# A change to a kernel

A Trainium2 kernel in raw Bass. Each change is traced through the code before it is run; then its result is given, and at the end why.

## The inputs

The reference program's inputs, by name, type and shape:

~~~text
L0_attn_x: float32 [16, 512, 128]
L0_attn_Wq: float32 [1024, 128]
L0_attn_Wk: float32 [256, 128]
L0_attn_Wv: float32 [256, 128]
L0_attn_Wo: float32 [128, 1024]
L0_attn_qA: float32 [8, 128]
L0_attn_qB: float32 [1024, 8]
L0_attn_kA: float32 [8, 128]
L0_attn_kB: float32 [256, 8]
L0_attn_vA: float32 [8, 128]
L0_attn_vB: float32 [256, 8]
L0_attn_oA: float32 [8, 1024]
L0_attn_oB: float32 [128, 8]
L0_ffn_router_w: float32 [128, 64]
L0_ffn_router_b: float32 [64]
L0_ffn_w1: float32 [64, 128, 32]
L0_ffn_b1: float32 [64, 32]
L0_ffn_w2: float32 [64, 32, 128]
L0_ffn_b2: float32 [64, 128]
L0_ffn_sw1: float32 [2, 128, 256]
L0_ffn_sb1: float32 [2, 256]
L0_ffn_sw2: float32 [2, 256, 128]
L0_ffn_sb2: float32 [2, 128]
~~~

## The kernel

This version passes the check below. Parts that the changes do not touch are left out, as marked.

~~~python
from contextlib import ExitStack
import concourse.bass as bass
from concourse import mybir
F32 = mybir.dt.float32
F32R = mybir.dt.float32r
ALU = mybir.AluOpType
ACT = mybir.ActivationFunctionType
AX_X = mybir.AxisListType.X
P = 128
NQ, NKV, HD, RANK = 16, 4, 64, 8
HALF = HD // 2
NE, EH, TOPK = 64, 32, 8
ES, HS = 2, 256
EPS = 1e-5
LORA_SCALE = 16 / RANK
QK_SCALE = HD ** -0.5
class Batch:
    def __init__(self, const, reg=None):
        self.const, self.reg = const, reg
        self.parity = const % 2
    def plus(self, n):
        return Batch(self.const + n, self.reg)
    def index(self):
        return self.const if self.reg is None else self.reg * 2 + self.const
    def nth(self, per_batch, k):
        base = self.const * per_batch + k
        return base if self.reg is None else self.reg * (2 * per_batch) + base
    def has(self, per_batch, k):
        return self.const * per_batch + k > 0
def attention_block(nc, ctx, args, x1_dram):
    x, Wq, Wk, Wv, Wo, qA, qB, kA, kB, vA, vB, oA, oB, cos_t, sin_t, ident_d, sel_d = args
    NB, S, D = x.shape
    TT = S // P
    UNITS = NQ * TT
    GROUPS = UNITS // 4
    PAIRS = NQ // 2
    QKV = (NQ + 2 * NKV) * HD
    OCH = QKV // P
    PROJ = TT * (QKV // 512)
    assert D == P and S == 512 and NB % 2 == 0 and NB >= 4
    def sb(name, shape, dt=F32):
        return ctx.enter_context(nc.sbuf_tensor(name, shape, dt))
    def psum(name):
        return ctx.enter_context(nc.psum_tensor(name, [P, 512], F32))
    def sem(name):
        return ctx.enter_context(nc.semaphore(name))
# ... lines 47 to 64 left out
    INV_ROWS = 32 + NQ
# ... lines 66 to 131 left out
    def unit(u):
        g = u // 4
        pair, half = g // 2, g % 2
        qt = 2 * half + u % 4 // 2
        return pair * 2 + u % 2, qt
    assert UNITS % 3 == 1
    def bank_of(u):
        return ps_prep if u == UNITS - 1 else ps_scores[u % 3]
    def before_in_bank(u):
        return u - 4 if u < 3 else u - 3
    def tile_and_columns(n):
        return n // 3, (2, 0, 1)[n % 3]
# ... lines 144 to 149 left out
    JOBS = len(jobs)
    job_of = {job: j for j, job in enumerate(jobs)}
    assert max(job_at) < UNITS - 4
    PREP_PE = 1 + JOBS
    ATTEND_AT = {1: (0,), 2: (1,), 3: (2, 3)}
    PREP_STATS, PREP_NORM, PREP_X = 1, 5, 7
    POST_INV, POST_SCALE = 2, 3
    POST_PROJ = POST_SCALE + PAIRS
    POST_Y = POST_PROJ + PAIRS
    POST_NORM = [POST_Y + 6 + 2 * t for t in range(TT)]
    POST_SUM = POST_NORM[-1] + 2
    PER_POST_PE = 1 + PAIRS + 1
    def lora_of(o):
        return 0 if o < 8 else 1 if o < 10 else 2
# ... lines 164 to 166 left out
    def slots(eng, slot):
        slot(Batch(0), first=True, left=NB - 1)
        slot(Batch(1), left=NB - 2)
        if NB > 4:
            with eng.Fori(0, NB // 2 - 2) as i:
                slot(Batch(2, i), left=2)
                slot(Batch(3, i), left=2)
        slot(Batch(NB - 2), left=1)
        slot(Batch(NB - 1), left=0)
    @block.sync
    def _(sp):
# ... lines 178 to 193 left out
        def load_x(c):
            sp.wait_ge(prep_dve, c.nth(1, 0))
            sp.dma_start(x_in[:], x_tiles[:, bass.ds(c.index() * TT, TT), :]).then_inc(x_loaded, 16)
        def store_x1(a):
            sp.wait_ge(x1_done, a.nth(1, 1))
            sp.dma_start(x1_tiles[:, bass.ds(a.index() * TT, TT), :], x1[:]).then_inc(x1_stored, 16)
        def load_x_again(a):
            if a.has(1, 0):
                sp.wait_ge(x1_done, a.nth(1, 0))
            sp.dma_start(x_again[:], x_tiles[:, bass.ds(a.index() * TT, TT), :]).then_inc(x_again_loaded, 16)
        def slot(b, left=0, first=False):
            if left >= 2:
                load_x(b.plus(2))
            if not first:
                load_x_again(b.plus(-1))
                store_x1(b.plus(-1))
# ... lines 210 to 214 left out
    @block.gpsimd
    def _(pool):
        nc.gpsimd.memset(minus_half[:], -0.5)
        nc.gpsimd.memset(eps[:], EPS).then_inc(ready_pool, 1)
        pool.wait_ge(ready_pool, 1)
        def rstd_of(which, b, stat, done, chain_value):
            pool.wait_ge(stat, b.nth(1, 1))
            nc.gpsimd.tensor_tensor(rstd[:, which, :], mean_var[:, which, :, 1], eps[:], ALU.add).then_inc(pool_chain, 1)
            pool.wait_ge(pool_chain, chain_value)
            nc.gpsimd.tensor_tensor(rstd[:, which, :], rstd[:, which, :], minus_half[:], ALU.pow).then_inc(done, 1)
        def rotate(c, n):
            heads = 8 if tile_and_columns(n)[1] < 2 else NKV
            c4 = rope_c[n % 2][:, 0:heads * HD].rearrange("p (h e i) -> p h e i", e=2, i=HALF)
            s4 = rope_s[n % 2][:, 0:heads * HD].rearrange("p (h e i) -> p h e i", e=2, i=HALF)
            pool.wait_ge(roped, c.nth(PROJ, n + 1))
            nc.gpsimd.tensor_tensor(c4[:, :, 0, :], c4[:, :, 0, :], s4[:, :, 1, :], ALU.subtract)
            nc.gpsimd.tensor_tensor(c4[:, :, 1, :], c4[:, :, 1, :], s4[:, :, 0, :], ALU.add).then_inc(rope_sum, 1)
        def slot(b, left=0, first=False):
            if left:
                rstd_of(0, b.plus(1), prep_stat, prep_rstd, 2 if first else b.nth(2, 1))
            for n in range(PROJ):
                if left:
                    rotate(b.plus(1), n)
                if n == 3 and not first:
                    rstd_of(1, b.plus(-1), post_stat, post_rstd, b.nth(2, 2 if left else 1))
# ... lines 240 to 244 left out
    @block.scalar
    def _(act):
        act.wait_ge(set_pe, 1)
        nc.scalar.activation(lora_b[:, 0:4, :], ps_scores[0][0:RANK, :], ACT.Copy, scale=LORA_SCALE)
        nc.scalar.activation(lora_b[:, 4:8, :], ps_scores[1][0:RANK, :], ACT.Copy, scale=LORA_SCALE)
        nc.scalar.activation(lora_b[:, 8:12, :], ps_scores[2][0:RANK, :], ACT.Copy, scale=LORA_SCALE)
        nc.scalar.activation(lora_b[:, 12, :], ps_turned[0][0:RANK, 0:P], ACT.Copy, scale=LORA_SCALE).then_inc(set_act, 1)
        act.wait_ge(set_pe, 2)
        for n in range(3):
            for c0, c1, is_v in ((0, 512, False),) if n < 2 else ((0, 256, False), (256, 512, True)):
# ... lines 255 to 259 left out
        ins.then_inc(set_act, 1)
        act.wait_ge(set_pe, 3)
        nc.scalar.activation(wo_t[:, 0:4, :], ps_turned[1][:].rearrange("p (c d) -> p c d", c=4), ACT.Copy)
        nc.scalar.activation(wo_t[:, 4:8, :], ps_out[:].rearrange("p (c d) -> p c d", c=4), ACT.Copy).then_inc(set_act, 1)
        def x_hi(c):
            act.wait_ge(prep_pe, c.nth(PREP_PE, 1))
            nc.scalar.activation(xt_hi[:], ps_prep[:], ACT.Copy).then_inc(xt_hi_done, 1)
        def stack_hi(c, j, n):
            tt, col = tile_and_columns(n)
            cols = slice(tt * P, tt * P + P)
            act.wait_ge(prep_pe, c.nth(PREP_PE, 1 + j + 1))
            for s in range(2):
                rows = slice(s * HD, s * HD + HD)
# ... lines 273 to 280 left out
        def exp(b, u):
            head, qt = unit(u)
            act.wait_ge(maxed, b.nth(UNITS, u + 1))
            if b.has(UNITS, u - 3):
                act.wait_ge(turned, b.nth(UNITS, u - 3))
            nc.scalar.activation(probs[:, u % 4, :], bank_of(u)[:], ACT.Exp,
                                 bias=neg_max[:, u % 4:u % 4 + 1],
                                 accum_out=sums[b.parity][:, qt, head:head + 1]).then_inc(exped, 1)
        def copy_turned(b, u):
            g = u // 4
            act.wait_ge(turned, b.nth(UNITS, u + 1))
            if u % 4 == 0 and b.has(GROUPS, g - 1):
                act.wait_ge(attended, b.nth(GROUPS, g - 1))
            qo = u % 4 // 2 * P
            nc.scalar.activation(probs_t[g % 2][:, u % 2, :, qo:qo + P],
                                 ps_turned[u % 2][:].rearrange("p (k q) -> p k q", k=4), ACT.Copy).then_inc(turned_out, 1)
        def copy_out(b, pair):
            act.wait_ge(attended, b.nth(GROUPS, 2 * pair + 2))
            if b.has(PAIRS, pair + 1 - PAIRS):
                act.wait_ge(projected, b.nth(PAIRS, pair + 1 - PAIRS))
            nc.scalar.activation(o_t[:, pair, :], ps_out[:], ACT.Copy).then_inc(o_copied, 1)
        def inverse_hi(a):
            act.wait_ge(post_pe, a.nth(PER_POST_PE, 1))
            nc.scalar.activation(inv_split[0:NQ, :], ps_post[0:NQ, :], ACT.Copy).then_inc(inv_hi_done, 1)
        def copy_y(a):
            act.wait_ge(projected, a.nth(PAIRS, PAIRS))
            nc.scalar.activation(y_t[:], ps_post[:], ACT.Copy).then_inc(y_copied, 1)
        def slot(b, left=0, first=False):
            for u in range(UNITS):
                if u % 8 == 4 and (u >= 12 or not first):
                    copy_out(b if u >= 12 else b.plus(-1), (u // 8 - 1) % PAIRS)
                if u + 2 < UNITS:
                    exp(b, u + 2)
                elif left:
                    exp(b.plus(1), u + 2 - UNITS)
                copy_turned(b, u)
                if not first and u == POST_INV:
                    inverse_hi(b.plus(-1))
                if not first and u == POST_Y:
                    copy_y(b.plus(-1))
                if left and u == PREP_X:
                    x_hi(b.plus(1))
                if left and u in job_at:
                    j, job = job_at[u]
                    if job[0] == "turn":
                        stack_hi(b.plus(1), j, job[1])
# ... lines 327 to 330 left out
        exp(Batch(0), 1)
        slots(act, slot)
        copy_out(Batch(NB - 1), PAIRS - 1)
        inverse_hi(Batch(NB - 1))
        copy_y(Batch(NB - 1))
    @block.vector
    def _(dve):
# ... lines 338 to 345 left out
        def variance(which, src, stat):
            for t in range(TT):
                nc.vector.bn_stats(stats[:, which, t, :], src[:, t, :])
            dve.drain()
            for t in range(TT):
                last = nc.vector.bn_aggr(mean_var[:, which, t, :], stats[:, which, t, :])
            last.then_inc(stat, 1)
        def normalise(which, out, src, t):
            return nc.vector.tensor_scalar(out[:, t, :], src[:, t, :], mean_var[:, which, t, 0:1], rstd[:, which, t:t + 1],
                                           ALU.subtract, ALU.mult)
        def norm_x(c):
            dve.wait_ge(x_loaded, c.nth(16, 16))
            variance(0, x_in, prep_stat)
        def norm_x_out(c):
            dve.wait_ge(prep_rstd, c.nth(1, 1))
            if c.has(PREP_PE, 1 - PREP_PE):
                dve.wait_ge(prep_pe, c.nth(PREP_PE, 1 - PREP_PE))
            for t in range(TT):
                last = normalise(0, x_norm, x_in, t)
            last.then_inc(prep_dve, 1)
        def x_lo(c):
            dve.wait_ge(xt_hi_done, c.nth(1, 1))
            nc.vector.tensor_tensor(xt_lo[:], ps_prep[:], xt_hi[:].bitcast(F32), ALU.subtract).then_inc(prep_free, 1)
        def rope_products(c, j, n):
# ... lines 370 to 374 left out
            sn = sin_sb[:, tt, :].unsqueeze(1).to_broadcast([P, width // HALF, HALF])
            nc.vector.tensor_tensor(rope_c[r][:, 0:width].rearrange("p (h i) -> p h i", i=HALF), src, cs, ALU.mult)
            if col == 2:
                if c.has(GROUPS, -GROUPS):
                    dve.wait_ge(attended, c.nth(GROUPS, -GROUPS))
                nc.vector.tensor_copy(v_sb[c.parity][:, tt, :], ps_prep[:, width:512])
            nc.vector.tensor_tensor(rope_s[r][:, 0:width].rearrange("p (h i) -> p h i", i=HALF), src, sn,
                                    ALU.mult).then_inc(roped, 1)
        def stack_lo(c, n):
            tt, col = tile_and_columns(n)
# ... lines 385 to 398 left out
        def do_job(c, j, job):
            if job[0] == "proj":
                rope_products(c, j, job[1])
            else:
                stack_lo(c, job[1])
        def maxima(b, u):
            dve.wait_ge(scored, b.nth(UNITS, u + 1))
            if b.has(UNITS, u - 3):
                dve.wait_ge(exped, b.nth(UNITS, u - 3))
            nc.vector.reduce_max(neg_max[:, u % 4:u % 4 + 1], bank_of(u)[:], AX_X, negate=True).then_inc(maxed, 1)
        def inverse(a):
            dve.wait_ge(exped, a.nth(UNITS, UNITS))
            if a.has(PER_POST_PE, 1 - PER_POST_PE):
                dve.wait_ge(post_pe, a.nth(PER_POST_PE, 1 - PER_POST_PE))
            nc.vector.reciprocal(inv_sum[:], sums[a.parity][:]).then_inc(inv_done, 1)
        def inverse_lo(a):
            dve.wait_ge(inv_hi_done, a.nth(1, 1))
            nc.vector.tensor_tensor(inv_split[32:32 + NQ, :], ps_post[0:NQ, :], inv_split[0:NQ, :].bitcast(F32), ALU.subtract).then_inc(inv_lo_done, 1)
        def scale_out(a, pair):
            dve.wait_ge(post_pe, a.nth(PER_POST_PE, 2 + pair))
            dve.wait_ge(o_copied, a.nth(PAIRS, pair + 1))
            nc.vector.tensor_tensor(o_t[:, pair, :], o_t[:, pair, :], ps_post[:], ALU.mult).then_inc(scaled, 1)
        def y_stats(a):
            dve.wait_ge(post_pe, a.nth(PER_POST_PE, PER_POST_PE))
            variance(1, ps_post[:].rearrange("p (t d) -> p t d", t=TT), post_stat)
        def y_norm(a, t):
            if t == 0:
                dve.wait_ge(post_rstd, a.nth(1, 1))
                if a.has(16, 0):
                    dve.wait_ge(x1_stored, a.nth(16, 0))
            normalise(1, x1, ps_post[:].rearrange("p (t d) -> p t d", t=TT), t).then_inc(post_dve, 1)
        def residual(a):
            dve.wait_ge(post_dve, a.nth(TT, TT))
            dve.wait_ge(x_again_loaded, a.nth(16, 16))
            nc.vector.tensor_tensor(x1[:], x1[:], x_again[:], ALU.add).then_inc(x1_done, 1)
        def slot(b, left=0, first=False):
            for u in range(UNITS):
                if u + 3 < UNITS:
                    maxima(b, u + 3)
                elif left:
                    maxima(b.plus(1), u + 3 - UNITS)
                if left and u == PREP_STATS:
                    norm_x(b.plus(1))
                if left and u == PREP_NORM:
                    norm_x_out(b.plus(1))
                if left and u == PREP_X:
                    x_lo(b.plus(1))
                if left and u in job_at:
                    do_job(b.plus(1), *job_at[u])
                if not first:
                    a = b.plus(-1)
                    if u == 0:
                        inverse(a)
                    if u == POST_INV:
                        inverse_lo(a)
                    if POST_SCALE <= u < POST_SCALE + PAIRS:
                        scale_out(a, u - POST_SCALE)
                    if u == POST_Y + 2:
                        y_stats(a)
                    if u in POST_NORM:
                        y_norm(a, POST_NORM.index(u))
                    if u == POST_SUM:
                        residual(a)
        c = Batch(0)
        norm_x(c)
        norm_x_out(c)
        x_lo(c)
# ... lines 466 to 480 left out
    def _(pe):
        mm, turn = nc.tensor.matmul, nc.tensor.transpose
        pe.wait_ge(const_loaded, 64)
        pe.wait_ge(w_loaded, 12 * 16)
# ... lines 485 to 488 left out
        for o in range(OCH):
            out = ps_scores[o // 4][:, o % 4 * P:(o % 4 + 1) * P]
            mm(out, w_raw[:, o, :], ident[:], start=True, stop=False)
            last = mm(out, lora_a[:, lora_of(o), :], lora_b[:, o, :], start=False, stop=True)
        last.then_inc(set_pe, 1)
        for o in range(PAIRS):
            out = (ps_turned[1], ps_out)[o // 4][:, o % 4 * P:(o % 4 + 1) * P]
            mm(out, wo_raw[:, o * P:(o + 1) * P], ident[:], start=True, stop=False)
            last = mm(out, oa_raw[:, o * P:(o + 1) * P], lora_b[:, OCH, :], start=False, stop=True)
        last.then_inc(set_pe, 1)
        pe.wait_ge(set_dve, 3)
        pe.wait_ge(set_act, 3)
        def turn_x(c):
            pe.wait_ge(prep_dve, c.nth(1, 1))
            if c.has(UNITS, -UNITS):
                pe.wait_ge(exped, c.nth(UNITS, -UNITS))
            elif c.has(PREP_PE, 0):
                pe.wait_ge(stacked, c.nth(PROJ, 0))
            for t in range(TT):
                last = turn(ps_prep[:, t * P:(t + 1) * P], x_norm[:, t, :], ident[:])
            last.then_inc(prep_pe, 1)
        def wait_prep_free(c, j):
            if j == 0:
                pe.wait_ge(prep_free, c.nth(1, 1))
            elif jobs[j - 1][0] == "proj":
                pe.wait_ge(roped, c.nth(PROJ, jobs[j - 1][1] + 1))
            else:
                pe.wait_ge(stacked, c.nth(PROJ, jobs[j - 1][1] + 1))
        def do_job(c, j, job):
# ... lines 518 to 520 left out
            if job[0] == "proj":
                rows, cols = slice(tt * P, tt * P + P), slice(col * 512, col * 512 + 512)
                mm(ps_prep[:], xt_hi[:, rows], wqkv_hi[:, cols], start=True, stop=False)
                mm(ps_prep[:], xt_hi[:, rows], wqkv_lo[:, cols], start=False, stop=False)
                mm(ps_prep[:], xt_lo[:, rows], wqkv_hi[:, cols], start=False, stop=True).then_inc(prep_pe, 1)
            else:
                pe.wait_ge(rope_sum, c.nth(PROJ, n + 1))
# ... lines 528 to 530 left out
        def scores(b, u, left=1):
# ... lines 532 to 541 left out
            q = q_stack[b.parity][:, head, qt * P:(qt + 1) * P]
            mm(out[:], q, k_stack[b.parity][:, head // 4, 0, :], start=True, stop=False)
            mm(out[:], q, k_stack[b.parity][:, head // 4, 1, :], start=False, stop=True).then_inc(scored, 1)
        def turn_probs(b, u):
            pe.wait_ge(exped, b.nth(UNITS, u + 1))
            if b.has(UNITS, u - 1):
                pe.wait_ge(turned_out, b.nth(UNITS, u - 1))
            for k in range(4):
                last = turn(ps_turned[u % 2][:, k * P:(k + 1) * P], probs[:, u % 4, k * P:(k + 1) * P], ident[:])
            last.then_inc(turned, 1)
        def attend(b, g, k):
            pair, half = g // 2, g % 2
            if k == 0:
                pe.wait_ge(turned_out, b.nth(UNITS, 4 * g + 4))
                if half == 0 and b.has(PAIRS, pair):
                    pe.wait_ge(o_copied, b.nth(PAIRS, pair))
            for j in range(2):
                kv = (2 * pair + j) // 4
                last = mm(ps_out[HD * j:HD * j + HD, half * 256:half * 256 + 256],
                          v_sb[b.parity][:, k, kv * HD:(kv + 1) * HD], probs_t[g % 2][:, j, k, :],
                          start=(k == 0), stop=(k == 3))
            if k == 3:
                last.then_inc(attended, 1)
        def inverse_rows(a):
            pe.wait_ge(inv_done, a.nth(1, 1))
            if a.has(1, 0):
                pe.wait_ge(post_dve, a.nth(TT, 0))
            for t in range(TT):
                last = turn(ps_post[0:NQ, t * P:(t + 1) * P], inv_sum[:, t, :], ident[:])
            last.then_inc(post_pe, 1)
        def spread_inverse(a, pair):
            if pair == 0:
                pe.wait_ge(inv_lo_done, a.nth(1, 1))
            else:
                pe.wait_ge(scaled, a.nth(PAIRS, pair))
            mm(ps_post[:], sel[:, pair * P:(pair + 1) * P], inv_split[:], start=True, stop=True).then_inc(post_pe, 1)
        def project(a, pair):
            pe.wait_ge(scaled, a.nth(PAIRS, PAIRS))
            mm(ps_post[:], wo_t[:, pair, :], o_t[:, pair, :], start=(pair == 0), stop=(pair == PAIRS - 1)).then_inc(projected, 1)
        def turn_y(a):
            pe.wait_ge(y_copied, a.nth(1, 1))
            for t in range(TT):
                last = turn(ps_post[:, t * P:(t + 1) * P], y_t[:, t * P:(t + 1) * P], ident[:])
            last.then_inc(post_pe, 1)
        def slot(b, left=0, first=False):
            for u in range(UNITS):
                turn_probs(b, u)
                if u + 3 < UNITS:
                    scores(b, u + 3, left)
                elif left:
                    scores(b.plus(1), u + 3 - UNITS)
                if u >= 4 or not first:
                    for k in ATTEND_AT.get(u % 4, ()):
                        attend(b if u >= 4 else b.plus(-1), (u // 4 - 1) % GROUPS, k)
                if left and u == PREP_X - 1:
                    turn_x(b.plus(1))
                if left and u in job_at:
                    do_job(b.plus(1), *job_at[u])
                if not first:
                    a = b.plus(-1)
                    if u == POST_INV - 1:
                        inverse_rows(a)
                    if POST_SCALE <= u < POST_SCALE + PAIRS:
                        spread_inverse(a, u - POST_SCALE)
                    if POST_PROJ <= u < POST_PROJ + PAIRS:
                        project(a, u - POST_PROJ)
                    if u == POST_Y + 1:
                        turn_y(a)
# ... lines 610 to 612 left out
            do_job(c, j, job)
        for u in range(3):
            scores(c, u)
        slots(pe, slot)
        a = Batch(NB - 1)
        for k in range(4):
            attend(a, GROUPS - 1, k)
        inverse_rows(a)
        for pair in range(PAIRS):
            spread_inverse(a, pair)
        for pair in range(PAIRS):
            project(a, pair)
        turn_y(a)
def experts_block(nc, ctx, args, x1_dram, out):
    router_w, router_b, w1, b1, w2, b2, sw1, sb1, sw2, sb2, ident_d = args
    NB, S, D = x1_dram.shape
    TT = S // P
    EC = NE * EH // P
    EPC = P // EH
    SC = ES * HS // P
    CHUNKS = EC + SC
    assert D == P and CHUNKS % 4 == 0
    def sb(name, shape, dt=F32):
        return ctx.enter_context(nc.sbuf_tensor(name, shape, dt))
    def psum(name):
        return ctx.enter_context(nc.psum_tensor(name, [P, 512], F32))
    def sem(name):
        return ctx.enter_context(nc.semaphore(name))
    w1_sb = sb("w1_sb", [P, CHUNKS * P])
    w1_hi = sb("w1_hi", [P, CHUNKS * P], F32R)
    w1_lo = sb("w1_lo", [P, CHUNKS * P], F32R)
    w2_sb = sb("w2_sb", [P, CHUNKS, D])
    w2_hi = sb("w2_hi", [P, CHUNKS, D], F32R)
    w2_lo = sb("w2_lo", [P, CHUNKS, D], F32R)
    bias_rows = sb("bias_rows", [CHUNKS + ES, P])
    bias_cols = sb("bias_cols", [P, CHUNKS + ES])
    sb2_sum = sb("sb2_sum", [P, 1])
    b2_sb = sb("b2_sb", [P, D])
    b2_hi = sb("b2_hi", [P, D], F32R)
    b2_lo = sb("b2_lo", [P, D], F32R)
    router_sb = sb("router_sb", [P, NE])
    router_bias = sb("router_bias", [P, NE])
    spread_raw = sb("spread_raw", [P, EC * P])
    spread = sb("spread", [P, EC * P], F32R)
    ident2 = sb("ident2", [P, P])
    xe_in = sb("xe_in", [P, TT, D])
    xe_norm = sb("xe_norm", [P, TT, D])
    xe_t = sb("xe_t", [P, S])
    xe_hi = [sb(f"xe_hi{i}", [P, S], F32R) for i in range(2)]
    xe_lo = [sb(f"xe_lo{i}", [P, S], F32R) for i in range(2)]
    weight_t = [sb(f"weight_t{i}", [P, S], F32R) for i in range(2)]
    hidden = sb("hidden", [P, 4, S])
    gated = sb("gated", [P, 4, S])
    gated_hi = sb("gated_hi", [P, 4, S], F32R)
    gated_lo = sb("gated_lo", [P, 4, S], F32R)
    logits = sb("logits", [P, TT, NE])
    expo = sb("expo", [P, TT, NE])
    chosen = sb("chosen", [P, TT, NE])
    weights = sb("weights", [P, TT, NE])
    weight_split = sb("weight_split", [P, TT, 2, NE])
    top8 = sb("top8", [P, TT, TOPK])
    small = sb("small", [P, 5, TT])
    ye_t = sb("ye_t", [P, S])
    xe_again = sb("xe_again", [P, TT, D])
    out_sb = sb("out_sb", [P, TT, D])
    stats = sb("stats2", [P, 2, TT, 6])
    mean_var = sb("mean_var2", [P, 2, TT, 2])
    rstd = sb("rstd2", [P, 2, TT])
    minus_half = sb("minus_half2", [P, TT])
    eps = sb("eps2", [P, TT])
    ps_hidden = [psum(f"ps_hidden{i}") for i in range(2)]
    ps_weight = [psum(f"ps_weight{i}") for i in range(3)]
    ps_y = [psum(f"ps_y{i}") for i in range(2)]
    ps_prep = psum("ps_prep2")
    loaded_small = sem("loaded_small")
    loaded_w1 = sem("loaded_w1")
# ... lines 689 to 697 left out
    pool_chain2 = sem("pool_chain2")
    prep_pe2 = sem("prep_pe2")
    xe_copied = sem("xe_copied")
    split_dve = sem("split_dve")
    route_dve = sem("route_dve")
    route_exp = sem("route_exp")
    weight_ready = sem("weight_ready")
    up_done = sem("up_done")
    activated = sem("activated")
    weighted = sem("weighted")
    gated_hi_done = sem("gated_hi_done")
    gated_lo_done = sem("gated_lo_done")
    down_done = sem("down_done")
    ye_copied = sem("ye_copied")
    post_pe2 = sem("post_pe2")
    post_stat2 = sem("post_stat2")
    post_rstd2 = sem("post_rstd2")
    post_dve2 = sem("post_dve2")
    xe_again_loaded = sem("xe_again_loaded")
    out_done = sem("out_done")
    out_stored = sem("out_stored")
    N_STATS, N_OUT, N_TURN, N_SPLIT, R_LOGITS, R_SHIFT, R_EXP = 0, 2, 3, 4, 4, 5, 6
    R_PROBS, R_TOP, R_MATCH, R_PICK, R_WEIGH, R_LO, R_TURN, R_COPY = 8, 9, 10, 11, 12, 13, 14, 14
    Y_TURN, Y_STATS, Y_NORM, Y_SUM = 1, 3, 16, 18
    LEAD = 3
    PREP_PE = 3
    ROUTE = 11
    x1_tiles = x1_dram.rearrange("b (t p) d -> p (b t) d", p=P)
    out_tiles = out.rearrange("b (t p) d -> p (b t) d", p=P)
    block = ctx.enter_context(nc.Block())
    def slots(eng, slot):
        slot(Batch(0), first=True, left=NB - 1)
        slot(Batch(1), left=NB - 2)
        if NB > 4:
            with eng.Fori(0, NB // 2 - 2) as i:
                slot(Batch(2, i), left=2)
                slot(Batch(3, i), left=2)
        slot(Batch(NB - 2), left=1)
        slot(Batch(NB - 1), left=0)
    @block.sync
    def _(sp):
        sp.dma_start(xe_in[:], x1_tiles[:, 0:TT, :]).then_inc(xe_loaded, 16)
        sp.dma_start(ident2[:], ident_d).then_inc(loaded_small, 16)
        sp.dma_start(router_sb[:], router_w).then_inc(loaded_small, 16)
        sp.dma_start(router_bias[:], router_b.partition_broadcast(P)).then_inc(loaded_small, 16)
        sp.dma_start(bias_rows[0:EC, :], b1.rearrange("(c e) h -> c (e h)", e=EPC)).then_inc(loaded_small, 16)
        sp.dma_start(bias_rows[EC:CHUNKS, :], sb1.rearrange("e (c h) -> (e c) h", h=P)).then_inc(loaded_small, 16)
        sp.dma_start(bias_rows[CHUNKS:CHUNKS + ES, :], sb2).then_inc(loaded_small, 16)
        sp.dma_start(b2_sb[0:NE, :], b2).then_inc(loaded_small, 16)
        sp.dma_start(b2_sb[NE:2 * NE, :], b2).then_inc(loaded_small, 16)
        sp.dma_start(w1_sb[:, 0:EC * P].rearrange("d (e h) -> d e h", e=NE), w1.rearrange("e d h -> d e h")).then_inc(loaded_w1, 16)
        sp.dma_start(w1_sb[:, EC * P:CHUNKS * P].rearrange("d (e h) -> d e h", e=ES), sw1.rearrange("e d h -> d e h")).then_inc(loaded_w1, 16)
        sp.dma_start(w2_sb[:, 0:EC, :], w2.rearrange("(c e) h d -> (e h) c d", e=EPC)).then_inc(loaded_w2, 16)
        sp.dma_start(w2_sb[:, EC:CHUNKS, :], sw2.rearrange("e (c h) d -> h (e c) d", h=P)).then_inc(loaded_w2, 16)
        def load_x1(c):
            sp.wait_ge(norm_dve, c.nth(1, 0))
            sp.dma_start(xe_in[:], x1_tiles[:, bass.ds(c.index() * TT, TT), :]).then_inc(xe_loaded, 16)
        def load_again(a):
            if a.has(1, 0):
                sp.wait_ge(out_done, a.nth(1, 0))
            sp.dma_start(xe_again[:], x1_tiles[:, bass.ds(a.index() * TT, TT), :]).then_inc(xe_again_loaded, 16)
        def store(a):
            sp.wait_ge(out_done, a.nth(1, 1))
            sp.dma_start(out_tiles[:, bass.ds(a.index() * TT, TT), :], out_sb[:]).then_inc(out_stored, 16)
        def slot(b, left=0, first=False):
            if left >= 2:
                load_x1(b.plus(2))
            if not first:
                load_again(b.plus(-1))
                store(b.plus(-1))
        load_x1(Batch(1))
        slots(sp, slot)
        load_again(Batch(NB - 1))
        store(Batch(NB - 1))
        sp.wait_ge(out_stored, 16 * NB)
    @block.gpsimd
    def _(pool):
        nc.gpsimd.memset(minus_half[:], -0.5)
        nc.gpsimd.memset(eps[:], EPS)
        nc.gpsimd.memset(spread_raw[:], 0.0).then_inc(set_pool, 1)
        pool.wait_ge(set_pool, 1)
        view = spread_raw[:].rearrange("p (c e h) -> p c e h", c=EC, e=EPC)
        for half in range(2):
            nc.gpsimd.affine_select(out=view, in_=view, compare_op=ALU.not_equal, fill=1.0, base=-half * NE,
                                    pattern=[[-EPC, EC], [-1, EPC], [0, EH]], channel_multiplier=1).then_inc(set_pool, 1)
            pool.wait_ge(set_pool, 2 + half)
        def rstd_of(which, b, stat, done, chain_value):
            pool.wait_ge(stat, b.nth(1, 1))
            nc.gpsimd.tensor_tensor(rstd[:, which, :], mean_var[:, which, :, 1], eps[:], ALU.add).then_inc(pool_chain2, 1)
            pool.wait_ge(pool_chain2, chain_value)
            nc.gpsimd.tensor_tensor(rstd[:, which, :], rstd[:, which, :], minus_half[:], ALU.pow).then_inc(done, 1)
        def gate_lo(b, c):
            pool.wait_ge(gated_hi_done, b.nth(CHUNKS, c + 1))
            if b.has(CHUNKS, c - 3):
                pool.wait_ge(down_done, b.nth(CHUNKS, c - 3))
            nc.gpsimd.tensor_tensor(gated_lo[:, c % 4, :], gated[:, c % 4, :], gated_hi[:, c % 4, :].bitcast(F32),
                                    ALU.subtract).then_inc(gated_lo_done, 1)
        def slot(b, left=0, first=False):
            for c in range(CHUNKS):
                if c + LEAD < CHUNKS:
                    gate_lo(b, c + LEAD)
                elif left:
                    gate_lo(b.plus(1), c + LEAD - CHUNKS)
                if left and c == N_STATS:
                    rstd_of(0, b.plus(1), norm_stat, norm_rstd, 2 if first else b.nth(2, 1))
                if not first and c == Y_STATS:
                    rstd_of(1, b.plus(-1), post_stat2, post_rstd2, b.nth(2, 2 if left else 1))
        rstd_of(0, Batch(0), norm_stat, norm_rstd, 1)
        for c in range(LEAD):
            gate_lo(Batch(0), c)
        slots(pool, slot)
        rstd_of(1, Batch(NB - 1), post_stat2, post_rstd2, 2 * NB)
    @block.scalar
    def _(act):
        act.wait_ge(set_pe2, 1)
        nc.scalar.activation(bias_cols[:], ps_y[0][:, 0:CHUNKS + ES], ACT.Copy).then_inc(set_act2, 1)
        act.wait_ge(set_act2, 1)
        act.wait_ge(set_dve2, 1)
        def copy_x(c):
            act.wait_ge(prep_pe2, c.nth(PREP_PE, 1))
            if c.has(2, 0):
                act.wait_ge(split_dve, c.nth(2, 0))
            nc.scalar.activation(xe_t[:], ps_prep[:], ACT.Copy).then_inc(xe_copied, 1)
        def activate(b, c):
            act.wait_ge(up_done, b.nth(CHUNKS, c + 1))
            if c < EC:
                if b.has(EC, max(c - 3, 0)):
                    act.wait_ge(weighted, b.nth(EC, max(c - 3, 0)))
                dst = hidden
            else:
                act.wait_ge(gated_lo_done, b.nth(CHUNKS, c - 3))
                dst = gated
            nc.scalar.activation(dst[:, c % 4, :], ps_hidden[c % 2][:], ACT.Silu, bias=bias_cols[:, c:c + 1]).then_inc(activated, 1)
        def exponentials(c):
            act.wait_ge(route_dve, c.nth(ROUTE, 3))
            nc.scalar.activation(expo[:], logits[:], ACT.Exp).then_inc(route_exp, 1)
        def copy_y(b):
            act.wait_ge(down_done, b.nth(CHUNKS, CHUNKS))
            if b.has(1, 0):
                act.wait_ge(post_pe2, b.nth(1, 0))
            nc.scalar.activation(ye_t[:], ps_y[b.parity][:], ACT.Identity, bias=sb2_sum[:, 0:1]).then_inc(ye_copied, 1)
        def slot(b, left=0, first=False):
            for c in range(CHUNKS):
                if not first and c == 0:
                    copy_y(b.plus(-1))
                if c + LEAD < CHUNKS:
                    activate(b, c + LEAD)
                elif left:
                    activate(b.plus(1), c + LEAD - CHUNKS)
                if left and c == N_TURN:
                    copy_x(b.plus(1))
                if left and c == R_EXP:
                    exponentials(b.plus(1))
        copy_x(Batch(0))
        exponentials(Batch(0))
        for c in range(LEAD):
            activate(Batch(0), c)
        slots(act, slot)
        copy_y(Batch(NB - 1))
    @block.vector
    def _(dve):
        def variance(which, src, stat):
            for t in range(TT):
                nc.vector.bn_stats(stats[:, which, t, :], src[:, t, :])
            dve.drain()
            for t in range(TT):
                last = nc.vector.bn_aggr(mean_var[:, which, t, :], stats[:, which, t, :])
            last.then_inc(stat, 1)
        def normalise(which, out, src, t):
            return nc.vector.tensor_scalar(out[:, t, :], src[:, t, :], mean_var[:, which, t, 0:1], rstd[:, which, t:t + 1],
                                           ALU.subtract, ALU.mult)
        def norm_x(c):
            dve.wait_ge(xe_loaded, c.nth(16, 16))
            variance(0, xe_in, norm_stat)
        def norm_out(c):
            dve.wait_ge(norm_rstd, c.nth(1, 1))
            if c.has(PREP_PE, 1 - PREP_PE):
                dve.wait_ge(prep_pe2, c.nth(PREP_PE, 1 - PREP_PE))
            for t in range(TT):
                last = normalise(0, xe_norm, xe_in, t)
            last.then_inc(norm_dve, 1)
        def split_x(c):
            dve.wait_ge(xe_copied, c.nth(1, 1))
            if c.has(CHUNKS, -CHUNKS):
                dve.wait_ge(up_done, c.nth(CHUNKS, -CHUNKS))
            nc.vector.tensor_copy(xe_hi[c.parity][:], xe_t[:]).then_inc(split_dve, 1)
            dve.wait_ge(split_dve, c.nth(2, 1))
            nc.vector.tensor_tensor(xe_lo[c.parity][:], xe_t[:], xe_hi[c.parity][:].bitcast(F32), ALU.subtract).then_inc(split_dve, 1)
        def per_token(k):
            return small[:, k, :].unsqueeze(2).to_broadcast([P, TT, NE])
        def shift_logits(c):
            dve.wait_ge(prep_pe2, c.nth(PREP_PE, 2))
            bias = router_bias[:].unsqueeze(1).to_broadcast([P, TT, NE])
            nc.vector.tensor_tensor(logits[:], ps_prep[:, 0:TT * NE].rearrange("p (t e) -> p t e", t=TT), bias, ALU.add).then_inc(route_dve, 1)
            dve.wait_ge(route_dve, c.nth(ROUTE, 1))
            nc.vector.reduce_max(small[:, 0, :], logits[:], AX_X, negate=True).then_inc(route_dve, 1)
            dve.wait_ge(route_dve, c.nth(ROUTE, 2))
            nc.vector.tensor_tensor(logits[:], logits[:], per_token(0), ALU.add).then_inc(route_dve, 1)
        def probabilities(c):
            dve.wait_ge(route_exp, c.nth(1, 1))
            nc.vector.reduce_sum(small[:, 1, :], expo[:], AX_X).then_inc(route_dve, 1)
            dve.wait_ge(route_dve, c.nth(ROUTE, 4))
            nc.vector.reciprocal(small[:, 2, :], small[:, 1, :]).then_inc(route_dve, 1)
            dve.wait_ge(route_dve, c.nth(ROUTE, 5))
            nc.vector.tensor_tensor(expo[:], expo[:], per_token(2), ALU.mult).then_inc(route_dve, 1)
        def top(c):
            dve.drain()
            for t in range(TT):
                last = nc.vector.max(top8[:, t, :], expo[:, t, :])
            last.then_inc(route_dve, 1)
        def match(c):
            dve.wait_ge(route_dve, c.nth(ROUTE, 7))
            nc.vector.reduce_sum(small[:, 3, :], top8[:], AX_X)
            for t in range(TT):
                last = nc.vector.match_replace(chosen[:, t, :], top8[:, t, :], expo[:, t, :], -1.0)
            last.then_inc(route_dve, 1)
        def pick(c):
            dve.wait_ge(route_dve, c.nth(ROUTE, 8))
            nc.vector.scalar_tensor_tensor(weights[:], chosen[:], 0.0, expo[:], ALU.is_lt, ALU.mult)
            nc.vector.reciprocal(small[:, 4, :], small[:, 3, :]).then_inc(route_dve, 1)
        def weigh(c):
            dve.wait_ge(route_dve, c.nth(ROUTE, 9))
            nc.vector.tensor_tensor(weights[:], weights[:], per_token(4), ALU.mult).then_inc(route_dve, 1)
            dve.wait_ge(route_dve, c.nth(ROUTE, 10))
            if c.has(PREP_PE, 0):
                dve.wait_ge(prep_pe2, c.nth(PREP_PE, 0))
            nc.vector.tensor_copy(weight_split[:, :, 0, :].bitcast(F32R), weights[:]).then_inc(weight_ready, 1)
        def weigh_lo(c):
            dve.wait_ge(weight_ready, c.nth(2, 1))
            nc.vector.tensor_tensor(weight_split[:, :, 1, :], weights[:], weight_split[:, :, 0, :], ALU.subtract).then_inc(weight_ready, 1)
        def copy_weights(c):
            dve.wait_ge(prep_pe2, c.nth(PREP_PE, 3))
            if c.has(CHUNKS, -CHUNKS):
                dve.wait_ge(down_done, c.nth(CHUNKS, -CHUNKS))
            nc.vector.tensor_copy(weight_t[c.parity][:], ps_prep[:]).then_inc(route_dve, 1)
        def weigh_hidden(b, c):
            dve.wait_ge(activated, b.nth(CHUNKS, c + 1))
            if b.has(CHUNKS, c - 3):
                dve.wait_ge(gated_lo_done, b.nth(CHUNKS, c - 3))
            nc.vector.tensor_tensor(gated[:, c % 4, :], hidden[:, c % 4, :], ps_weight[c % 3][:], ALU.mult).then_inc(weighted, 1)
        def gate(b, c):
            if c < EC:
                weigh_hidden(b, c)
                dve.wait_ge(weighted, b.nth(EC, c + 1))
            else:
                dve.wait_ge(activated, b.nth(CHUNKS, c + 1))
            if b.has(CHUNKS, c - 3):
                dve.wait_ge(down_done, b.nth(CHUNKS, c - 3))
            nc.vector.tensor_copy(gated_hi[:, c % 4, :], gated[:, c % 4, :]).then_inc(gated_hi_done, 1)
        def y_stats(a):
            dve.wait_ge(post_pe2, a.nth(1, 1))
            variance(1, ps_y[a.parity][:].rearrange("p (t d) -> p t d", t=TT), post_stat2)
        def y_norm(a):
            dve.wait_ge(post_rstd2, a.nth(1, 1))
            if a.has(16, 0):
                dve.wait_ge(out_stored, a.nth(16, 0))
            for t in range(TT):
                last = normalise(1, out_sb, ps_y[a.parity][:].rearrange("p (t d) -> p t d", t=TT), t)
            last.then_inc(post_dve2, 1)
        def y_sum(a):
            dve.wait_ge(post_dve2, a.nth(1, 1))
            dve.wait_ge(xe_again_loaded, a.nth(16, 16))
            nc.vector.tensor_tensor(out_sb[:], out_sb[:], xe_again[:], ALU.add).then_inc(out_done, 1)
        ROUTER = {N_STATS: norm_x, N_OUT: norm_out, N_SPLIT: split_x, R_SHIFT: shift_logits, R_PROBS: probabilities,
                  R_TOP: top, R_MATCH: match, R_PICK: pick, R_WEIGH: weigh, R_LO: weigh_lo, R_COPY: copy_weights}
        def slot(b, left=0, first=False):
            for c in range(CHUNKS):
                if c + LEAD < CHUNKS:
                    gate(b, c + LEAD)
                elif left:
                    gate(b.plus(1), c + LEAD - CHUNKS)
                if left and c in ROUTER:
                    ROUTER[c](b.plus(1))
                if not first and c == Y_STATS:
                    y_stats(b.plus(-1))
                if not first and c == Y_NORM:
                    y_norm(b.plus(-1))
                if not first and c == Y_SUM:
                    y_sum(b.plus(-1))
        c = Batch(0)
        dve.wait_ge(loaded_small, 8 * 16)
        norm_x(c)
        norm_out(c)
        dve.wait_ge(set_act2, 1)
        nc.vector.tensor_tensor(sb2_sum[:], bias_cols[:, CHUNKS:CHUNKS + 1], bias_cols[:, CHUNKS + 1:CHUNKS + 2], ALU.add).then_inc(set_dve2, 1)
        nc.vector.tensor_copy(b2_hi[:], b2_sb[:]).then_inc(set_dve2, 1)
        dve.wait_ge(set_dve2, 2)
        nc.vector.tensor_tensor(b2_lo[:], b2_sb[:], b2_hi[:].bitcast(F32), ALU.subtract).then_inc(set_dve2, 1)
        split_x(c)
        shift_logits(c)
        probabilities(c)
        top(c)
        match(c)
        pick(c)
        weigh(c)
        weigh_lo(c)
        dve.wait_ge(loaded_w1, 32)
        nc.vector.tensor_copy(w1_hi[:], w1_sb[:]).then_inc(set_dve2, 1)
# ... lines 996 to 999 left out
        dve.wait_ge(loaded_w2, 32)
        nc.vector.tensor_copy(w2_hi[:], w2_sb[:]).then_inc(set_dve2, 1)
        dve.wait_ge(set_dve2, 7)
        nc.vector.tensor_tensor(w2_lo[:], w2_sb[:], w2_hi[:].bitcast(F32), ALU.subtract).then_inc(set_dve2, 1)
        copy_weights(c)
        for k in range(LEAD):
            gate(c, k)
        slots(dve, slot)
# ... lines 1008 to 1011 left out
    def _(pe):
        mm, turn = nc.tensor.matmul, nc.tensor.transpose
        def turn_x(c):
            pe.wait_ge(norm_dve, c.nth(1, 1))
            if c.has(ROUTE, 0):
                pe.wait_ge(route_dve, c.nth(ROUTE, 0))
            for t in range(TT):
                last = turn(ps_prep[:, t * P:(t + 1) * P], xe_norm[:, t, :], ident2[:])
            last.then_inc(prep_pe2, 1)
        def make_logits(c):
            pe.wait_ge(xe_copied, c.nth(1, 1))
            for t in range(TT):
                last = mm(ps_prep[:, t * NE:(t + 1) * NE], xe_t[:, t * P:(t + 1) * P], router_sb[:], start=True, stop=True)
            last.then_inc(prep_pe2, 1)
        def turn_weights(c):
            pe.wait_ge(weight_ready, c.nth(2, 2))
            for t in range(TT):
                last = turn(ps_prep[:, t * P:(t + 1) * P], weight_split[:, t, :, :].rearrange("p a e -> p (a e)"), ident2[:])
            last.then_inc(prep_pe2, 1)
        def up(b, c):
            if c == 0:
                pe.wait_ge(split_dve, b.nth(2, 2))
                pe.wait_ge(route_dve, b.nth(ROUTE, ROUTE))
            if b.has(CHUNKS, c - 1):
                pe.wait_ge(activated, b.nth(CHUNKS, c - 1))
            if c < EC:
                if b.has(EC, max(c - 2, 0)):
                    pe.wait_ge(weighted, b.nth(EC, max(c - 2, 0)))
                mm(ps_weight[c % 3][:], spread[:, c * P:(c + 1) * P], weight_t[b.parity][:], start=True, stop=True)
            cols = slice(c * P, (c + 1) * P)
            out = ps_hidden[c % 2][:]
            mm(out, w1_hi[:, cols], xe_hi[b.parity][:], start=True, stop=False)
            mm(out, w1_hi[:, cols], xe_lo[b.parity][:], start=False, stop=False)
            mm(out, w1_lo[:, cols], xe_hi[b.parity][:], start=False, stop=True).then_inc(up_done, 1)
        def down(b, c):
            out = ps_y[b.parity][:]
            if c == 0:
                if b.has(1, -1):
                    pe.wait_ge(post_dve2, b.nth(1, -1))
                mm(out, b2_hi[:], weight_t[b.parity][:], start=True, stop=False)
                mm(out, b2_lo[:], weight_t[b.parity][:], start=False, stop=False)
            pe.wait_ge(gated_hi_done, b.nth(CHUNKS, c + 1))
            mm(out, w2_hi[:, c, :], gated_hi[:, c % 4, :], start=False, stop=False)
            mm(out, w2_lo[:, c, :], gated_hi[:, c % 4, :], start=False, stop=False)
            pe.wait_ge(gated_lo_done, b.nth(CHUNKS, c + 1))
            mm(out, w2_hi[:, c, :], gated_lo[:, c % 4, :], start=False, stop=(c == CHUNKS - 1)).then_inc(down_done, 1)
        def turn_y(a):
            pe.wait_ge(ye_copied, a.nth(1, 1))
            for t in range(TT):
                last = turn(ps_y[a.parity][:, t * P:(t + 1) * P], ye_t[:, t * P:(t + 1) * P], ident2[:])
            last.then_inc(post_pe2, 1)
        def slot(b, left=0, first=False):
            for c in range(CHUNKS):
                down(b, c)
                if c + LEAD < CHUNKS:
                    up(b, c + LEAD)
                elif left:
                    up(b.plus(1), c + LEAD - CHUNKS)
                if left and c == N_TURN:
                    turn_x(b.plus(1))
                if left and c == R_LOGITS:
                    make_logits(b.plus(1))
                if left and c == R_TURN:
                    turn_weights(b.plus(1))
                if not first and c == Y_TURN:
                    turn_y(b.plus(-1))
        pe.wait_ge(loaded_small, 8 * 16)
# ... lines 1079 to 1083 left out
        pe.wait_ge(set_dve2, 6)
        for k in range(LEAD):
            up(c, k)
        pe.wait_ge(set_act2, 1)
# ... lines 1088 to 1090 left out
def layer_kernel(nc, x, Wq, Wk, Wv, Wo, qA, qB, kA, kB, vA, vB, oA, oB, router_w, router_b,
                 w1, b1, w2, b2, sw1, sb1, sw2, sb2, cos_t, sin_t, ident_d, sel_d, out):
    x1_dram = nc.dram_tensor("x_after_attention", x.shape, F32, kind="Internal").ap()
    with ExitStack() as ctx:
        attention_block(nc, ctx, (x, Wq, Wk, Wv, Wo, qA, qB, kA, kB, vA, vB, oA, oB, cos_t, sin_t, ident_d, sel_d), x1_dram)
    with ExitStack() as ctx:
        experts_block(nc, ctx, (router_w, router_b, w1, b1, w2, b2, sw1, sb1, sw2, sb2, ident_d), x1_dram, out)
_INS = ['L0_attn_x', 'L0_attn_Wq', 'L0_attn_Wk', 'L0_attn_Wv', 'L0_attn_Wo', 'L0_attn_qA', 'L0_attn_qB', 'L0_attn_kA',
# ... lines 1099 to 1104 left out
    def tiled(a):
        return np.ascontiguousarray(a.astype(np.float32).reshape(seq // P, P, HALF).transpose(1, 0, 2))
# ... lines 1107 to 1110 left out
def kernel(**inputs):
# ... lines 1112 to 1114 left out
    from concourse.bass_utils import run_bass_kernel_spmd as _run
    nc = _bacc.Bacc("TRN2", target_bir_lowering=False, num_devices=1)
    arrays = {f"in_{name}_dram": _np.ascontiguousarray(inputs[name]) for name in _INS}
    shape = inputs['L0_attn_x'].shape
    arrays.update({f"const_{name}_dram": a for name, a in _constants(shape[1]).items()})
    args = [nc.dram_tensor(name, a.shape, _mybir.dt.from_np(a.dtype), kind="ExternalInput").ap()
            for name, a in arrays.items()]
    args.append(nc.dram_tensor("out_0_dram", shape, _mybir.dt.float32, kind="ExternalOutput").ap())
# ... lines 1123 to 1126 left out
~~~

## The check

Each version is built for the chip and then run in the instruction-level simulator with its race detector on. The run must end, and the outputs must be finite and agree with the reference within bounds. A version can fail by a data race, a semaphore race, a deadlock, NaN or inf, wrong values, a read of memory that it has not written, or a refusal by the build. The simulator fills memory that was never written with NaN and refuses most reads of bytes that still belong to an earlier tile. The race detector takes semaphore waits and drains, with what follows from them, as order. Queue order serves between TensorE's matmuls and transposes, except in the row-tile case below; on another engine it does not order a compute instruction's write after an earlier compute instruction's read, whatever the distance. It also counts as data races, when nothing orders them, two engines on one PSUM bank and 32-partition quadrant, reads included; two matmuls from different row tiles of one tiling mode into one bank and quadrant; and two Pool instructions in which different Q7 cores both read or both write the same 16 partitions, the cores being counted from each operand's start partition. A wait on an engine's compute instruction covers its earlier compute instructions. Most reads of SBUF or PSUM bytes last written under another tensor's name are refused, padding included.

## Change 1, to the kernel above

~~~diff
--- before.py
+++ after.py
@@ -631,7 +631,9 @@
     EPC = P // EH
     SC = ES * HS // P
     CHUNKS = EC + SC
-    assert D == P and CHUNKS % 4 == 0
+    LEAD = 4
+    RING = LEAD + 1
+    assert D == P and CHUNKS % RING == 0
     def sb(name, shape, dt=F32):
         return ctx.enter_context(nc.sbuf_tensor(name, shape, dt))
     def psum(name):
@@ -661,10 +663,10 @@
     xe_hi = [sb(f"xe_hi{i}", [P, S], F32R) for i in range(2)]
     xe_lo = [sb(f"xe_lo{i}", [P, S], F32R) for i in range(2)]
     weight_t = [sb(f"weight_t{i}", [P, S], F32R) for i in range(2)]
-    hidden = sb("hidden", [P, 4, S])
-    gated = sb("gated", [P, 4, S])
-    gated_hi = sb("gated_hi", [P, 4, S], F32R)
-    gated_lo = sb("gated_lo", [P, 4, S], F32R)
+    hidden = sb("hidden", [P, RING, S])
+    gated = sb("gated", [P, RING, S])
+    gated_hi = sb("gated_hi", [P, RING, S], F32R)
+    gated_lo = sb("gated_lo", [P, RING, S], F32R)
     logits = sb("logits", [P, TT, NE])
     expo = sb("expo", [P, TT, NE])
     chosen = sb("chosen", [P, TT, NE])
@@ -716,10 +718,9 @@
     xe_again_loaded = sem("xe_again_loaded")
     out_done = sem("out_done")
     out_stored = sem("out_stored")
-    N_STATS, N_OUT, N_TURN, N_SPLIT, R_LOGITS, R_SHIFT, R_EXP = 0, 2, 3, 4, 4, 5, 6
-    R_PROBS, R_TOP, R_MATCH, R_PICK, R_WEIGH, R_LO, R_TURN, R_COPY = 8, 9, 10, 11, 12, 13, 14, 14
-    Y_TURN, Y_STATS, Y_NORM, Y_SUM = 1, 3, 16, 18
-    LEAD = 3
+    N_STATS, N_OUT, N_TURN, N_SPLIT, R_LOGITS, R_SHIFT, R_EXP = 19, 2, 4, 5, 5, 5, 6
+    R_PROBS, R_TOP, R_MATCH, R_PICK, R_WEIGH, R_LO, R_TURN, R_COPY = 7, 8, 9, 9, 10, 10, 12, 12
+    Y_TURN, Y_STATS, Y_NORM, Y_SUM = 1, 0, 16, 18
     PREP_PE = 3
     ROUTE = 11
     x1_tiles = x1_dram.rearrange("b (t p) d -> p (b t) d", p=P)
@@ -788,9 +789,9 @@
             nc.gpsimd.tensor_tensor(rstd[:, which, :], rstd[:, which, :], minus_half[:], ALU.pow).then_inc(done, 1)
         def gate_lo(b, c):
             pool.wait_ge(gated_hi_done, b.nth(CHUNKS, c + 1))
-            if b.has(CHUNKS, c - 3):
-                pool.wait_ge(down_done, b.nth(CHUNKS, c - 3))
-            nc.gpsimd.tensor_tensor(gated_lo[:, c % 4, :], gated[:, c % 4, :], gated_hi[:, c % 4, :].bitcast(F32),
+            if b.has(CHUNKS, c + 1 - RING):
+                pool.wait_ge(down_done, b.nth(CHUNKS, c + 1 - RING))
+            nc.gpsimd.tensor_tensor(gated_lo[:, c % RING, :], gated[:, c % RING, :], gated_hi[:, c % RING, :].bitcast(F32),
                                     ALU.subtract).then_inc(gated_lo_done, 1)
         def slot(b, left=0, first=False):
             for c in range(CHUNKS):
@@ -821,13 +822,13 @@
         def activate(b, c):
             act.wait_ge(up_done, b.nth(CHUNKS, c + 1))
             if c < EC:
-                if b.has(EC, max(c - 3, 0)):
-                    act.wait_ge(weighted, b.nth(EC, max(c - 3, 0)))
+                if b.has(EC, max(c + 1 - RING, 0)):
+                    act.wait_ge(weighted, b.nth(EC, max(c + 1 - RING, 0)))
                 dst = hidden
             else:
-                act.wait_ge(gated_lo_done, b.nth(CHUNKS, c - 3))
+                act.wait_ge(gated_lo_done, b.nth(CHUNKS, c + 1 - RING))
                 dst = gated
-            nc.scalar.activation(dst[:, c % 4, :], ps_hidden[c % 2][:], ACT.Silu, bias=bias_cols[:, c:c + 1]).then_inc(activated, 1)
+            nc.scalar.activation(dst[:, c % RING, :], ps_hidden[c % 2][:], ACT.Silu, bias=bias_cols[:, c:c + 1]).then_inc(activated, 1)
         def exponentials(c):
             act.wait_ge(route_dve, c.nth(ROUTE, 3))
             nc.scalar.activation(expo[:], logits[:], ACT.Exp).then_inc(route_exp, 1)
@@ -932,18 +933,18 @@
             nc.vector.tensor_copy(weight_t[c.parity][:], ps_prep[:]).then_inc(route_dve, 1)
         def weigh_hidden(b, c):
             dve.wait_ge(activated, b.nth(CHUNKS, c + 1))
-            if b.has(CHUNKS, c - 3):
-                dve.wait_ge(gated_lo_done, b.nth(CHUNKS, c - 3))
-            nc.vector.tensor_tensor(gated[:, c % 4, :], hidden[:, c % 4, :], ps_weight[c % 3][:], ALU.mult).then_inc(weighted, 1)
+            if b.has(CHUNKS, c + 1 - RING):
+                dve.wait_ge(gated_lo_done, b.nth(CHUNKS, c + 1 - RING))
+            nc.vector.tensor_tensor(gated[:, c % RING, :], hidden[:, c % RING, :], ps_weight[c % 3][:], ALU.mult).then_inc(weighted, 1)
         def gate(b, c):
             if c < EC:
                 weigh_hidden(b, c)
                 dve.wait_ge(weighted, b.nth(EC, c + 1))
             else:
                 dve.wait_ge(activated, b.nth(CHUNKS, c + 1))
-            if b.has(CHUNKS, c - 3):
-                dve.wait_ge(down_done, b.nth(CHUNKS, c - 3))
-            nc.vector.tensor_copy(gated_hi[:, c % 4, :], gated[:, c % 4, :]).then_inc(gated_hi_done, 1)
+            if b.has(CHUNKS, c + 1 - RING):
+                dve.wait_ge(down_done, b.nth(CHUNKS, c + 1 - RING))
+            nc.vector.tensor_copy(gated_hi[:, c % RING, :], gated[:, c % RING, :]).then_inc(gated_hi_done, 1)
         def y_stats(a):
             dve.wait_ge(post_pe2, a.nth(1, 1))
             variance(1, ps_y[a.parity][:].rearrange("p (t d) -> p t d", t=TT), post_stat2)
@@ -1051,10 +1052,10 @@
                 mm(out, b2_hi[:], weight_t[b.parity][:], start=True, stop=False)
                 mm(out, b2_lo[:], weight_t[b.parity][:], start=False, stop=False)
             pe.wait_ge(gated_hi_done, b.nth(CHUNKS, c + 1))
-            mm(out, w2_hi[:, c, :], gated_hi[:, c % 4, :], start=False, stop=False)
-            mm(out, w2_lo[:, c, :], gated_hi[:, c % 4, :], start=False, stop=False)
+            mm(out, w2_hi[:, c, :], gated_hi[:, c % RING, :], start=False, stop=False)
+            mm(out, w2_lo[:, c, :], gated_hi[:, c % RING, :], start=False, stop=False)
             pe.wait_ge(gated_lo_done, b.nth(CHUNKS, c + 1))
-            mm(out, w2_hi[:, c, :], gated_lo[:, c % 4, :], start=False, stop=(c == CHUNKS - 1)).then_inc(down_done, 1)
+            mm(out, w2_hi[:, c, :], gated_lo[:, c % RING, :], start=False, stop=(c == CHUNKS - 1)).then_inc(down_done, 1)
         def turn_y(a):
             pe.wait_ge(ye_copied, a.nth(1, 1))
             for t in range(TT):
~~~

### Trace

1. The diff in order.
 - Constants: `LEAD = 4`, `RING = LEAD + 1`, and the assert becomes `CHUNKS % RING == 0`.
 - Buffers: `hidden`, `gated`, `gated_hi` and `gated_lo` go from 4 to 5 slots.
 - Schedule: the positions N_*, R_* and Y_* are renumbered, and the old `LEAD = 3` goes.
 - `gate_lo`, `activate`, `weigh_hidden` and `gate`: slots become `c % RING`, and waits `c - 3` become `c + 1 - RING`, on `down_done`, `weighted` and `gated_lo_done`.
 - `down`: its matmuls read slot `c % RING`.

2. Sizes. EC = 64*32/128 = 16 and SC = 2*256/128 = 4, so CHUNKS = 20 and 20 % 5 = 0. The assert holds. Each ring buffer grows by 512*4 = 2048 bytes per partition, 8192 in all. The two w1 and w2 families take 6*10240 = 61440 bytes, the four rings 40960, the two spread buffers 16384, and the rest some tens of KiB. The Trainium skill's SBUF page gives about 208 KiB usable, so space is no concern.

3. Does the ring keep its slots safe?
 - The first reuse is chunk 5 in slot 0. `activate(0, 5)` waits `weighted` >= max(1, 0) = 1, so `weigh_hidden(0)` has read `hidden[0]`.
 - `weigh_hidden(5)` waits `gated_lo_done` >= 1. That covers the Pool read of `gated[0]`, and Pool itself waited on `gated_hi_done` 1, which covers the Vector copy out of `gated[0]`.
 - `gate(5)` waits `down_done` >= 1 before it rewrites `gated_hi[0]`, and `gate_lo(5)` waits the same count.
 - Middle trip: chunk 12, slot 2, waits for counts of 8, which cover chunk 7, the previous owner.
 - Last trip: chunk 19, slot 4, writes `gated` straight from ScalarE after `gated_lo_done` >= 15, which covers chunk 14. The five-slot reuse closes there.

4. Do the PSUM banks carry a lead of 4? `up(c)` waits `activated` >= c - 1, which frees `ps_hidden[c % 2]` from chunk c - 2. It also waits `weighted` >= c - 2, which frees `ps_weight[c % 3]` from chunk c - 3. Neither depends on LEAD.

5. Can the longer prologue block? `up(3)` is now in the PE prologue and waits `weighted` >= 1 and `activated` >= 2. The Vector queue reaches `gate(c, 0)` after `copy_weights(c)`, and that gate needs only `activated` >= 1, which comes from `up(0)`. `activate(0, 3)` has no `weighted` wait, since `has(16, 0)` is false for batch 0. Chunk 3 then follows. The few setup lines on PE and Vector that are left out show nothing against this; the printed counts on `set_dve2` (3 printed, then 4 for `w1_hi`, with `w2_hi` followed by a wait for 7) account for the Vector ones.

6. The renumbered router positions. `N_STATS` is now 19 while `N_OUT` is 2. Do both still refer to the same batch in the same slot? In the Vector `slot`:
 `if left and c in ROUTER: ROUTER[c](b.plus(1))`
 Both positions call with `b.plus(1)`. The Pool side is likewise `if left and c == N_STATS: rstd_of(0, b.plus(1), ...)`. No hunk alters these lines to `b.plus(2)`, nor adds a prologue `norm_x(Batch(1))`.

7. Vector in slot `Batch(0)`, by hand.
 - Before it: `norm_x(c)` and `norm_out(c)` for batch 0. `norm_stat` = 1, and Pool's `rstd_of(0, Batch(0), ...)` makes `norm_rstd` = 1.
 - c = 0: `gate(0, 4)`; 0 is no longer a key of ROUTER, and `Y_STATS` = 0 is skipped because `first` is true.
 - c = 1: `gate(0, 5)`.
 - c = 2: `gate(0, 6)`, then `norm_out(Batch(1))`, whose first line is `dve.wait_ge(norm_rstd, c.nth(1, 1))`, that is `norm_rstd` >= 2.

8. Who could raise `norm_rstd` to 2? Only Pool's `rstd_of(0, Batch(1), ...)`, which sits at c = 19 of Pool's slot 0 and begins with `pool.wait_ge(stat, b.nth(1, 1))`: `norm_stat` >= 2. The second `norm_stat` increment comes from `norm_x(Batch(1))`, at c = 19 of the same Vector slot, behind the blocked wait. Vector waits for Pool, and Pool waits for a later Vector instruction.

9. Could Pool get to c = 19 anyway? No. At c = 3 it calls `gate_lo(0, 7)`, which waits `gated_hi_done` >= 8; Vector has issued gates 0 to 6, so the count ends at 7. PE stalls at `down(0, 7)` for the same count, if not sooner. No schedule escapes: these are queue-order waits on one engine.

10. The other renumbered keys. ROUTER is a Python dict, and equal keys keep only the last value. `N_SPLIT` = `R_SHIFT` = 5 leaves `shift_logits` and drops `split_x`. `R_MATCH` = `R_PICK` = 9 drops `match`. `R_WEIGH` = `R_LO` = 10 drops `weigh`.
 So `split_dve` would stay at 2 and `up(Batch(1), 0)`, waiting for 4, would never start; `pick` would also wait on `route_dve` counts that `match` no longer supplies. These would hang too, but lie beyond the block in step 7.

11. Does anything fail before the block? Until c = 2 of slot 0 the changed accesses are the ring accesses of chunks 0 to 6, closed in steps 3 and 4. `turn_x(Batch(1))` waits `norm_dve` >= 2 and never runs, so no premature use of `ps_prep` or `xe_norm` occurs. The new `Y_STATS` = 0 does not act in the first slot.

12. Weighing. The certain fault is the cycle between `norm_out(Batch(1))` at c = 2 and `norm_x(Batch(1))` at c = 19, met in the first expert slot on every schedule. The lost dict entries are further hangs behind it. The ring itself looks sound. The forecast is a deadlock.

Verdict before the run: it deadlocks (chance of passing: 2 in 100).

### Result

The version deadlocked.

~~~text
DeadlockException: Deadlock detected!
simulate(): machine quiescent with 5 timeline(s) still parked — deadlock:
  Core 0: DVE waits for PL, PL waits for DVE.
  The program has branches, so an instruction said to be still to come may never run.
  Core 0: DVE is stuck at I-13156 (EventSemaphore, just before kernel.py:868): norm_rstd (Sem148) is 1 and must be >= 2. PL I-12030 (TensorTensor, kernel.py:789) would add 1, but comes 35 instructions after I-11977, where PL is stuck; 4 more instructions would add to it.
  Core 0: PL is stuck at I-11977 (EventSemaphore, just before kernel.py:794): gated_hi_done (Sem159) is 7 and must be >= 8. DVE I-13166 (TensorCopy, kernel.py:947) would add 1, but comes 8 instructions after I-13156, where DVE is stuck; 112 more instructions would add to it.
  Core 0: PE is stuck at I-14402 (EventSemaphore, just before kernel.py:1020): norm_dve (Sem146) is 1 and must be >= 2. DVE I-13160 (TensorScalarPtr, kernel.py:868) would add 1, but comes 4 instructions after I-13156, where DVE is stuck; 4 more instructions would add to it.
  Core 0: ACT is stuck at I-12511 (EventSemaphore, just before kernel.py:821): prep_pe2 (Sem150) is 3 and must be >= 4. PE I-14406 (Matmult, kernel.py:1020) would add 1, but comes 4 instructions after I-14402, where PE is stuck; 14 more instructions would add to it.
  Core 0: SP is stuck at I-11868 (DMACopy, kernel.py:755): norm_dve (Sem146) is 1 and must be >= 2. DVE I-13160 (TensorScalarPtr, kernel.py:868) would add 1, but comes 4 instructions after I-13156, where DVE is stuck; 4 more instructions would add to it.
~~~

## Trying a fix

Step 8 found it: norm_rstd is 1, needs 2, at norm_out(Batch(1)), while PL at gated_hi_done 7 of 8 cannot reach its rstd_of at N_STATS = 19. N_STATS must precede N_OUT and, for pool_chain2, not follow Y_STATS: hence 0. Step 10's three key collisions also need distinct positions.

~~~diff
--- before.py
+++ after.py
@@ -719,6 +719,6 @@
     out_done = sem("out_done")
     out_stored = sem("out_stored")
-    N_STATS, N_OUT, N_TURN, N_SPLIT, R_LOGITS, R_SHIFT, R_EXP = 19, 2, 4, 5, 5, 5, 6
-    R_PROBS, R_TOP, R_MATCH, R_PICK, R_WEIGH, R_LO, R_TURN, R_COPY = 7, 8, 9, 9, 10, 10, 12, 12
+    N_STATS, N_OUT, N_TURN, N_SPLIT, R_LOGITS, R_SHIFT, R_EXP = 0, 2, 4, 5, 5, 6, 6
+    R_PROBS, R_TOP, R_MATCH, R_PICK, R_WEIGH, R_LO, R_TURN, R_COPY = 7, 8, 9, 10, 11, 12, 12, 13
     Y_TURN, Y_STATS, Y_NORM, Y_SUM = 1, 0, 16, 18
     PREP_PE = 3
~~~

All eleven ROUTER keys are now distinct, norm_x precedes norm_out, and copy_weights at 13 precedes up(Batch(1), 0) at 16. With N_STATS and Y_STATS both 0, Pool still runs the prep chain first, so counts 2b+1 and 2b+2 hold. The new risk is y_stats at 0 waiting for turn_y at 1; PE needs there only chunks up to 3 activated and 2 weighted, already issued. A pass is likely. Chance of passing: 90 in 100.

The patched version passed the check.

The pass confirms the patched positions together; neither 0 nor each separated key was tested alone, and the patched version was not run on a chip. It cures the fault and adds no wait. The five-slot ring stays; `copy_weights` moves from 12 to 13. "PE needs there only" is false: `down(b, 1)` also wants two chunks on `gated_hi_done` and `gated_lo_done`, and `turn_y` wants `ye_copied`. `ROUTER` remains a dict that drops equal keys silently.

## Why change 1 failed

The rule is in the code: on an in-order queue, a wait placed ahead of the same engine's instruction on which the awaited increment depends never ends. Before the change, `N_STATS` = 0 stood ahead of `N_OUT` = 2 and the dict's keys were all distinct. A chip would hang too; the Trainium skill's page on debugging hangs names an unsatisfiable set of semaphore waits as a cause.

The trace in hindsight. The forecast was right, and steps 7 to 9 decided it.

One detail in step 9 is loose, though not false as hedged: "PE stalls at `down(0, 7)` for the same count, if not sooner" gives a place PE does not reach. `turn_x(Batch(1))` at `N_TURN` = 4 stops it first, as the message shows. Step 11 is too narrow where it limits the ring accesses before the block to chunks 0 to 6. ScalarE is parked in `copy_x(Batch(1))` at c = 4, so it has already activated chunks 7 and 8 into `hidden`, after `weighted` counts of 3 and 4, which cover the previous owners, chunks 2 and 3.

The dropped dict entries of step 10 follow from the printed keys, but no run reached them.

The trace left out one more hang behind the block. With `N_STATS` after `Y_STATS`, Pool in slot 1 would run the post chain first: its increment makes `pool_chain2` 3, while the wait asks for `b.nth(2, 2)` = 4. The fix saw the order that this chain needs.

Step 5 rested in part on left-out setup lines; the run reaching the first slot settles it.

To carry over. When the steps of a software pipeline are renumbered, check on each engine that a producer's position still precedes its consumer's for the same batch, that steps sharing one counting semaphore keep the order their counts assume, and that no two steps share a key in a dict that dispatches them.
